# A change to a kernel

A Trainium2 kernel in raw Bass. Each change is traced through the code before it is run; then its result is given, and at the end why.

## The inputs

The reference program's inputs, by name, type and shape:

~~~text
x: float32 [3125, 256]
src: int32 [50000]
dst: int32 [50000]
L0_gnn_weight1: float32 [256, 256]
L1_gnn_eps: float32 []
L1_gnn_W1: float32 [256, 512]
L1_gnn_b1: float32 [512]
L1_gnn_g1: float32 [512]
L1_gnn_beta1: float32 [512]
L1_gnn_W2: float32 [512, 1024]
L1_gnn_b2: float32 [1024]
L1_gnn_g2: float32 [1024]
L1_gnn_beta2: float32 [1024]
L1_gnn_W3: float32 [1024, 512]
L1_gnn_b3: float32 [512]
L1_gnn_g3: float32 [512]
L1_gnn_beta3: float32 [512]
L1_gnn_W4: float32 [512, 256]
L1_gnn_b4: float32 [256]
~~~

## The kernel

This version passes the check below. Parts that the changes do not touch are left out, as marked.

~~~python
import concourse.bass as bass
from concourse import mybir
from contextlib import ExitStack
def gnn_two_layer_program(nc, x, src, dst, W0, eps, W1, b1, g1, be1, W2, b2, g2, be2, W3, b3, g3, be3, W4, b4, out):
    f32, f32r, f16, i32 = mybir.dt.float32, mybir.dt.float32r, mybir.dt.float16, mybir.dt.int32
    ALU, ACT, AX = mybir.AluOpType, mybir.ActivationFunctionType, mybir.AxisListType
    N, D = x.shape
    E = src.shape[0]
    P = 128
    FULL = N // P
    REST = N - FULL * P
    NT = FULL + 1
    CW = 512
    QT = CW // P
    NC = FULL // QT
    TW = 64
    EP = 98
    ET = 4
    ROW = ET * P
    TILES = EP * ET
    EFULL = E // ROW
    ELEFT = E - EFULL * ROW
    WIN = 14
    KEYS = NT * WIN
    AW = 3168
    AW32 = AW // 2
    EDGE_HI = N - 20
    BANKS = 8
    RING = 8
    NWIN = (NC * CW + TW) // WIN
    SLOTS = 4
    UNSPLIT = 2.0 ** -11
    SPLIT = 2.0 ** 11
    LN_EPS = BN_EPS = 1e-5
    FAR = 1.0e6
    H1, H2, H3 = W1.shape[1], W2.shape[1], W3.shape[1]
    DK, K1, K2, K3 = D // P, H1 // P, H2 // P, H3 // P
    STATS = NC + 2
    ctx = ExitStack()
    with ctx:
        def sb(stack, name, shape, dt):
            return stack.enter_context(nc.sbuf_tensor(name, shape, dt))
        def sem(name):
            return ctx.enter_context(nc.semaphore(name))
        ident = sb(ctx, "ident", [P, P], f32)
        ident16 = sb(ctx, "ident16", [P, P], f16)
# ... lines 47 to 49 left out
        epsc = sb(ctx, "epsc", [P, 6], f32)
        w0 = sb(ctx, "w0", [P, DK, D], f32)
        b4row = sb(ctx, "b4row", [P, D], f32)
        bias = {1: sb(ctx, "bias1", [P, K1], f32), 2: sb(ctx, "bias2", [P, K2], f32), 3: sb(ctx, "bias3", [P, K3], f32)}
        gamma = {1: sb(ctx, "gamma1", [P, K1], f32), 2: sb(ctx, "gamma2", [P, K2], f32), 3: sb(ctx, "gamma3", [P, K3], f32)}
        beta = {1: sb(ctx, "beta1t", [P, K1], f32), 2: sb(ctx, "beta2t", [P, K2], f32), 3: sb(ctx, "beta3t", [P, K3], f32)}
        stats = sb(ctx, "stats", [P, K2, STATS, 6], f32)
# ... lines 57 to 60 left out
        ln_st = sb(ctx, "ln_st", [P, NT, 6], f32)
        ln_mv = sb(ctx, "ln_mv", [P, NT, 2], f32)
        ln_tmp = sb(ctx, "ln_tmp", [P, 4, NT], f32)
# ... lines 64 to 67 left out
        counts = sb(graph, "counts", [P, NT, AW], f16)
        feat = sb(graph, "feat", [P, NT, 2 * D], f16)
        build = ExitStack()
# ... lines 71 to 76 left out
        t_key = sb(build, "t_key", [P, TILES], f32)
        t_b = sb(build, "t_b", [P, TILES], f32)
        t_carry = sb(build, "t_carry", [P, TILES], f32)
        t_a16 = sb(build, "t_a16", [P, TILES], f32)
        t_dst = sb(build, "t_dst", [P, TILES], f32)
        base_i = sb(build, "base_i", [1, TILES // 4 + 4, 8], i32)
        build.close()
        conv = ExitStack()
        xt = sb(conv, "xt", [P, QT, D], f32)
        hp = sb(conv, "hp", [P, QT, D], f32)
        hl = sb(conv, "hl", [P, QT, 2 * D], f16)
        u = sb(conv, "u", [P, DK, CW], f32)
        w1 = sb(conv, "w1", [P, DK, H1], f32)
# ... lines 90 to 116 left out
        ps = [ctx.enter_context(nc.psum_tensor(f"ps{i}", [P, CW], f32)) for i in range(8)]
        base_dram = nc.dram_tensor("base_dram", (2, TILES), f32, kind="Internal").ap()
        feat_dram = nc.dram_tensor("feat_dram", (NT * P, 2 * D), f16, kind="Internal").ap()
        x1_dram = nc.dram_tensor("x1_dram", (NT * P, D), f32, kind="Internal").ap()
        tiled = {n: a.rearrange("(t p) d -> p t d", p=P) for n, a in
                 (("feat", feat_dram), ("x1", x1_dram), ("x", x[0:FULL * P, :]), ("out", out[0:FULL * P, :]))}
        c32 = counts[:, :, :].bitcast(f32)
        ci32 = counts[:, :, :].bitcast(i32)
        XC = 1280
        xs = c32[:, :, XC:XC + D]
        O = WIN
        def edges(row):
            return c32[0:EP, row, O:O + ROW]
        def edges_i(row):
            return ci32[0:EP, row, O:O + ROW]
        base_rows = base_i[:, :, :].rearrange("p g t -> p (g t)")
        SRC, DST, AI, BI, AF, BF, DF = range(7)
# ... lines 134 to 138 left out
        def z(k, c, w=CW):
            if w == CW:
                return c32[:, 2 * k:2 * k + 2, bass.ds(c * (CW // 2), CW // 2)]
            return c32[:, 2 * k:2 * k + 2, NC * CW // 2:NC * CW // 2 + TW // 2]
        def two(ap, w):
            return ap.rearrange("p (a b) -> p a b", a=2)
        pads_set, edges_in, pool_ready = sem("pads_set"), sem("edges_in"), sem("pool_ready")
        x_in = [sem(f"x_in{g}") for g in range(5)]
        consts_in, eps_in = sem("consts_in"), sem("eps_in")
        dve_step, act_step, pool_step = sem("dve_step"), sem("act_step"), sem("pool_step")
        nat_ready, lohi_ready, lohi_out, rows_in = sem("nat_ready"), sem("lohi_ready"), sem("lohi_out"), sem("rows_in")
        transposed, tables_ready = sem("transposed"), sem("tables_ready")
        ln_var, ln_sd, ln_norm, ln_relu, feat_ready = sem("ln_var"), sem("ln_sd"), sem("ln_norm"), sem("ln_relu"), sem("feat_ready")
        self_ready = sem("self_ready")
        onehots, counts_done, window_out = sem("onehots"), sem("counts_done"), sem("window_out")
        g_step, g_onehots, g_used, g_window = sem("g_step"), sem("g_onehots"), sem("g_used"), sem("g_window")
        built = sem("built")
        agg = {l: sem(f"agg{l}") for l in (0, 1)}
        u_out = {l: sem(f"u_out{l}") for l in (0, 1)}
        lin = {l: sem(f"lin{l}") for l in (0, 1)}
        x1_done, x_tile_in, l0_step, var0, sd0, norm0 = (sem(n) for n in ("x1_done", "x_tile_in", "l0_step", "var0", "sd0", "norm0"))
        relu0, hi0, lo0, x1b_done, x1_out, feat_out = (sem(n) for n in ("relu0", "hi0", "lo0", "x1b_done", "x1_out", "feat_out"))
        tail_clear = sem("tail_clear")
        feat_in = [sem(f"feat_in{g}") for g in range(5)]
# ... lines 163 to 178 left out
        def wait_apart(eng, semaphore, value):
            eng.wait_ge(semaphore, value)
            eng.sem_inc(waits_apart, 1)
        POOL_SETUP = 10
        KIN = {2: K1, 3: K2, 4: K3}
        MOUT = {2: K2, 3: K3, 4: QT}
        xgroups = [(0, 6), (6, 12), (12, 18), (18, 24), (24, 25)]
        block = ctx.enter_context(nc.Block())
        @block.sync
        def _(sp):
# ... lines 189 to 197 left out
            sp.wait_ge(pool_ready, POOL_SETUP)
            sp.dma_start(base_b[:, 0:TILES], base_dram[0, :].partition_broadcast(P)).then_inc(rows_in, 16)
            sp.dma_start(high_r, base_dram[1:2, :]).then_inc(rows_in, 16)
            sp.sem_inc(x1_out, 16)
            sp.sem_inc(feat_out, 16)
            sp.wait_ge(built, 2)
            sp.dma_start(w1[:, :, :], W1.rearrange("(k p) n -> p k n", p=P)).then_inc(w1_in, 16)
            def load_x(c):
                sp.wait_ge(x1_out, 16 * c + 16)
                sp.dma_start(xt[:, :, :], tiled["x"][:, bass.ds(c * QT, QT), :]).then_inc(x_tile_in, 16)
            def store(c):
                sp.wait_ge(x1b_done, c + 1)
                sp.dma_start(tiled["x1"][:, bass.ds(c * QT, QT), :], xt[:, :, :]).then_inc(x1_out, 16)
                sp.wait_ge(lo0, c + 1)
                sp.dma_start(tiled["feat"][:, bass.ds(c * QT, QT), :], hl[:, :, :]).then_inc(feat_out, 16)
            with sp.Fori(0, NC) as c:
                load_x(c)
                store(c)
            sp.wait_ge(tail_clear, 1)
            sp.dma_start(xt[0:REST, 0, :], x[FULL * P:N, :]).then_inc(x_tile_in, 16)
            sp.wait_ge(x1b_done, NC + 1)
            sp.dma_start(x1_dram[FULL * P:FULL * P + TW, :], xt[0:TW, 0, :]).then_inc(x1_out, 16)
            sp.wait_ge(lo0, NC + 1)
            sp.dma_start(feat_dram[FULL * P:FULL * P + TW, :], hl[0:TW, 0, :]).then_inc(feat_out, 16)
            sp.wait_ge(feat_out, 16 * (NC + 2))
            sp.wait_ge(agg[0], 2 * (NC + 1))
            for g, (a, b) in enumerate(xgroups[:4]):
                sp.dma_start(feat[:, a:b, :], tiled["feat"][:, a:b, :]).then_inc(feat_in[g], 16)
            sp.dma_start(feat[0:TW, FULL, :], feat_dram[FULL * P:FULL * P + TW, :]).then_inc(feat_in[4], 16)
            sp.wait_ge(agg[1], 2 * (NC + 1))
            for k in range(K1):
                sp.dma_start(raw_w[2][:, k, :], W2[k * P:(k + 1) * P, :]).then_inc(w2_in[k], 16)
            sp.dma_start(raw_w[3][:, :, :], W3.rearrange("(k p) n -> p k n", p=P)).then_inc(w3_in, 16)
            sp.dma_start(w4[:, :, :], W4.rearrange("(k p) n -> p k n", p=P)).then_inc(w4_in, 16)
# ... lines 232 to 234 left out
            def x1_load(c, b, lead):
                sp.dma_start(x1t[:, b, :, :], tiled["x1"][:, bass.ds(c * QT, QT), :]).then_inc(x1_in[b], 16)
            sp.wait_ge(bn_ready[2], 1)
            x1_load(0, 0, 0)
            x1_load(1, 1, 0)
            with sp.Fori(0, NC // 2 - 1) as j:
                for b in range(2):
                    c = 2 * j + b
                    sp.wait_ge(o_done, QT * (c + 3))
                    sp.dma_start(tiled["out"][:, bass.ds(c * QT, QT), :], ot[:, b, :, :]).then_inc(o_sent[b], 16)
                    x1_load(c + 2, b, 0)
            for b in range(2):
                c = NC - 2 + b
                sp.wait_ge(o_done, QT * (c + 3))
                sp.dma_start(tiled["out"][:, c * QT:(c + 1) * QT, :], ot[:, b, :, :]).then_inc(o_sent[b], 16)
                if b == 0:
                    sp.dma_start(x1t[0:TW, 0, 0, :], x1_dram[FULL * P:FULL * P + TW, :]).then_inc(x1_in[0], 16)
            sp.wait_ge(o_done, QT * (NC + 2) + 1)
            sp.dma_start(out[FULL * P:N, :], ot[0:REST, 0, 0, :]).then_inc(o_sent[0], 16)
            sp.wait_ge(o_sent[0], 16 * (NC // 2 + 2))
            sp.wait_ge(o_sent[1], 16 * (NC // 2 + 1))
        @block.gpsimd
        def _(pool):
            pool.memset(edges_i(SRC), P * NT).then_inc(pads_set, 1)
            pool.memset(edges_i(DST), N - 1).then_inc(pads_set, 1)
            pool.memset(xs[:, FULL, :], 0.0).then_inc(pool_ready, 1)
            pool.memset(ident[:, :], 0.0).then_inc(pool_ready, 1)
            pool.memset(zero16[:, :], 0.0).then_inc(pool_ready, 1)
            pool.iota(iota_key[:, :], [[1, KEYS]], base=0, channel_multiplier=0, allow_small_or_imprecise_dtypes=True).then_inc(pool_ready, 1)
            pool.iota(iota_b[:, :], [[1, P]], base=0, channel_multiplier=0, allow_small_or_imprecise_dtypes=True).then_inc(pool_ready, 1)
            pool.iota(iota_a[:, :], [[WIN, NT]], base=0, channel_multiplier=0, allow_small_or_imprecise_dtypes=True).then_inc(pool_ready, 1)
            pool.wait_ge(pool_ready, 6)
            pool.affine_select(out=ident[:, :], in_=ident[:, :], compare_op=ALU.not_equal, fill=1.0,
                               base=0, pattern=[[-1, P]], channel_multiplier=1).then_inc(pool_ready, 1)
            pool.wait_ge(pool_ready, 7)
            pool.tensor_copy(ident16[:, :], ident[:, :]).then_inc(pool_ready, 1)
            pool.memset(counts[:, :, 0:WIN], 0.0).then_inc(pool_ready, 1)
            pool.memset(counts[:, :, EDGE_HI:AW], 0.0).then_inc(pool_ready, 1)
            pool.wait_ge(consts_in, 16 * 10)
            def add_b4(c, q, p):
                pool.wait_ge(relu0, c + 1)
                pool.tensor_tensor(xt[0:p, 0:q, :], xt[0:p, 0:q, :], b4row[0:p, :].unsqueeze(1).to_broadcast([p, q, D]),
                                   ALU.add).then_inc(x1b_done, 1)
            with pool.Fori(0, NC) as c:
                add_b4(c, QT, P)
            add_b4(NC, 1, TW)
            pool.wait_ge(w3_in, 16)
            for k in range(K2):
                pool.tensor_copy(hi_w[3][:, k, :], raw_w[3][:, k, :]).then_inc(w_hi[3], 1)
                pool.wait_ge(w_hi[3], k + 1)
                pool.tensor_tensor(lo_w[3][:, k, :], raw_w[3][:, k, :], hi_w[3][:, k, :], ALU.subtract).then_inc(w_lo[3], 1)
        @block.scalar
        def _(act):
            for g, (a, b) in enumerate(xgroups[:4]):
                act.dma_start(xs[:, a:b, :], tiled["x"][:, a:b, :]).then_inc(x_in[g], 16)
            act.wait_ge(pool_ready, 1)
            act.dma_start(xs[0:REST, FULL, :], x[FULL * P:N, :]).then_inc(x_in[4], 16)
            act.dma_start(w0[:, :, :], W0.rearrange("(k p) n -> p k n", p=P)).then_inc(consts_in, 16)
            with nc.allow_non_contiguous_dma(reason="channel vectors, one value per partition"):
                for l, (b_, g_, be_) in {1: (b1, g1, be1), 2: (b2, g2, be2), 3: (b3, g3, be3)}.items():
                    for t, a in ((bias[l], b_), (gamma[l], g_), (beta[l], be_)):
                        act.dma_start(t[:, :], a.rearrange("(k p) -> p k", p=P)).then_inc(consts_in, 16)
                act.dma_start(b4row[:, :], b4.partition_broadcast(P)).then_inc(eps_in, 16)
                act.dma_start(epsc[:, 0:1], eps.partition_broadcast(P)).then_inc(eps_in, 16)
            act.wait_ge(ln_var, 1)
            act.activation(ln_tmp[:, 1, :], ln_tmp[:, 0, :], ACT.Sqrt).then_inc(ln_sd, 1)
            act.wait_ge(ln_norm, 1)
            n = 0
            for g in range(5):
                for s in range(5 * g, 5 * g + 5):
                    n += 1
                    act.activation(xs[:, s, :], xs[:, s, :], ACT.Relu, bias=ln_tmp[:, 3, s:s + 1], scale=ln_tmp[:, 2, s:s + 1]).then_inc(act_step, 1)
                act.wait_ge(act_step, n)
                act.activation(feat[:, 5 * g:5 * g + 5, 0:D], xs[:, 5 * g:5 * g + 5, :], ACT.Copy).then_inc(ln_relu, 1)
            act.sem_inc(window_out, 2 * BANKS)
            act.sem_inc(g_window, 1)
            act.wait_ge(tables_ready, 1)
            slow = act.value_load(flag_i[0:1, 0:1])
            with act.If(slow > 0):
                with act.Fori(0, NWIN) as w:
                    wait_apart(act, g_used, (w + 1) * TILES + RING)
                    act.activation(counts[:, :, bass.ds(w * WIN, WIN)], ps[0][:, 0:KEYS].rearrange("p (a w) -> p a w", w=WIN),
                                   ACT.Copy).then_inc(g_window, 1)
            with act.Else():
                with act.Fori(0, 2 * TILES, 2 * RING) as i:
                    for t0 in range(0, RING, 4):
                        _, firsts = nc.values_load_multi_w_load_instructions(
                            base_rows[0:1, bass.ds(i + 2 * t0, 4)], engines=(mybir.EngineType.Activation,), min_val=0, max_val=N - 1,
                            skip_runtime_bounds_check_because="a dst of the edge list")
                        for t, first in zip(range(t0, t0 + 4), firsts):
                            if t % 2 == 0:
                                wait_apart(act, counts_done, i + 2 * t + 4 + 2 * RING)
                            for n, (a0, a1) in enumerate(((0, NT // 2), (NT // 2, NT))):
                                act.wait_ge(window_out, i + 2 * t + 2 * BANKS - 1 + n)
                                act.activation(counts[:, a0:a1, bass.ds(first, WIN)],
                                               ps[t % BANKS][:, a0 * WIN:a1 * WIN].rearrange("p (a w) -> p a w", w=WIN),
                                               ACT.Copy).then_inc(window_out, 1)
            def sd_relu(c, q, p):
                act.wait_ge(var0, c + 1)
                act.activation(ln_tmp[0:p, 1, 0:q], ln_tmp[0:p, 0, 0:q], ACT.Sqrt).then_inc(sd0, 1)
                act.wait_ge(norm0, c + 1)
                for t in range(q):
                    ins = act.activation(hp[0:p, t, :], xt[0:p, t, :], ACT.Relu, bias=ln_tmp[0:p, 3, t:t + 1], scale=ln_tmp[0:p, 2, t:t + 1])
                ins.then_inc(relu0, 1)
                act.wait_ge(feat_out, 16 * c + 16)
                act.wait_ge(relu0, c + 1)
                act.activation(hl[0:p, 0:q, 0:D], hp[0:p, 0:q, :], ACT.Copy).then_inc(hi0, 1)
            with act.Fori(0, NC) as c:
                sd_relu(c, QT, P)
# ... lines 344 to 346 left out
            def z1_out(c, w):
                for m in range(K1):
                    wait_apart(act, lin[1], K1 * c + m + 1 + K1)
                    act.activation(z(m, c, w), two(ps[m][:, 0:w], w), ACT.Identity, bias=bias[1][:, m:m + 1]).then_inc(z_out[1], 1)
            with act.Fori(0, NC) as c:
                z1_out(c, CW)
            z1_out(NC, TW)
            def bn_root(l, m):
                act.wait_ge(bn_var[l], 1)
                act.activation(bn_tmp[:, 1, 0:m], bn_tmp[:, 0, 0:m], ACT.Sqrt).then_inc(bn_sd[l], 1)
                if l == 1:
                    for k in range(K1):
                        act.wait_ge(w2_in[k], 16)
                        act.activation(hi_w[2][:, k, :], raw_w[2][:, k, :], ACT.Copy).then_inc(w_hi[2], 1)
                act.wait_ge(bn_ready[l], 1)
            def exp_relu(l, c, w):
                for k in range(KIN[l]):
                    wait_apart(act, er_used[l], KIN[l] * c + k + 1)
                    act.activation(two(e_buf[:, k % 2, 0:w], w), z(k, c, w), ACT.Exp, bias=bn_shift[:, k:k + 1], scale=bn_scale[:, k:k + 1])
                    act.activation(two(r_buf[:, k % 2, 0:w], w), z(k, c, w), ACT.Relu, bias=bn_shift[:, k:k + 1], scale=bn_scale[:, k:k + 1]).then_inc(er[l], 1)
            def z_store(l, c, w, ms, bank):
                for m in ms:
                    if m == MOUT[l] - 1:
                        wait_apart(act, act_used[l], KIN[l] * (c + 1) + SLOTS)
                    else:
                        wait_apart(act, prod[l], (MOUT[l] - 1) * c + m + 1)
                    act.activation(z(m, c, w), two(ps[bank + m][:, 0:w], w), ACT.Identity, bias=bias[l][:, m:m + 1]).then_inc(z_out[l], 1)
            HALF = K2 // 2
            bn_root(1, K1)
# ... lines 376 to 402 left out
        def _(dve):
            steps = [0]
            def done(ins):
                steps[0] += 1
                ins.then_inc(dve_step, 1)
                dve.wait_ge(dve_step, steps[0])
            def mark(ins):
                steps[0] += 1
                ins.then_inc(dve_step, 1)
            def sync():
                dve.wait_ge(dve_step, steps[0])
            dve.wait_ge(edges_in, 16 * 6)
# ... lines 415 to 417 left out
            sync()
            dve.tensor_scalar(edges(AF), edges_i(AI), float(WIN), None, ALU.mult).then_inc(nat_ready, 1)
            dve.tensor_copy(edges(BF), edges_i(BI)).then_inc(nat_ready, 1)
            by_tile = edges(DF).rearrange("p (j e) -> p j e", e=P)
            dve.tensor_reduce(lohi[:, 0, :], by_tile, AX.X, ALU.min).then_inc(lohi_ready, 1)
            dve.tensor_reduce(lohi[:, 1, :], by_tile, AX.X, ALU.max).then_inc(lohi_ready, 1)
            for g, (a, b) in enumerate(xgroups):
                dve.wait_ge(x_in[g], 16)
                for s in range(a, b):
                    mark(dve.bn_stats(ln_st[:, s, :], xs[:, s, :]))
            sync()
            for s in range(NT):
                mark(dve.bn_aggr(ln_mv[:, s, :], ln_st[:, s, :]))
            sync()
            dve.tensor_scalar(ln_tmp[:, 0, :], ln_mv[:, :, 1], LN_EPS, None, ALU.add).then_inc(ln_var, 1)
            dve.wait_ge(transposed, 3)
            for bank, t in ((0, t_a16), (1, t_b), (2, t_dst)):
                mark(dve.tensor_copy(t[:, :].rearrange("q (p j) -> q j p", j=ET), ps[bank][:, 0:TILES].rearrange("q (j p) -> q j p", j=ET)))
            dve.wait_ge(ln_sd, 1)
            done(dve.reciprocal(ln_tmp[:, 2, :], ln_tmp[:, 1, :]))
            done(dve.tensor_scalar(ln_tmp[:, 2, :], ln_tmp[:, 2, :], SPLIT, None, ALU.mult))
            dve.scalar_tensor_tensor(ln_tmp[:, 3, :], ln_mv[:, :, 0], -1.0, ln_tmp[:, 2, :], op0=ALU.mult, op1=ALU.mult).then_inc(ln_norm, 1)
            dve.wait_ge(rows_in, 32)
            mark(dve.memset(base_b[:, TILES:TILES + 1], FAR))
            mark(dve.tensor_copy(base_i[:, 0:TILES // 4, 0:4], base_b[0:1, 0:TILES].rearrange("p (g t) -> p g t", t=4)))
            mark(dve.tensor_tensor(rel_t, t_dst[:, :], base_b[:, 0:TILES], ALU.subtract))
            mark(dve.memset(bad, 0.0))
            sync()
# ... lines 446 to 459 left out
            sync()
            done(dve.tensor_scalar(bad[:, 2, 0:TILES - 1], bad[:, 2, 0:TILES - 1], 1.0, None, ALU.is_lt))
            done(dve.tensor_reduce(flag_f[:, :], bad, AX.XY, ALU.add))
            done(dve.tensor_copy(flag_i[:, :], flag_f[:, :]))
            dve.memset(flag_f[:, :], 0.0).then_inc(tables_ready, 1)
            for g in range(5):
                dve.wait_ge(ln_relu, g + 1)
                dve.tensor_tensor(feat[:, 5 * g:5 * g + 5, D:2 * D], xs[:, 5 * g:5 * g + 5, :], feat[:, 5 * g:5 * g + 5, 0:D],
                                  ALU.subtract).then_inc(feat_ready, 1)
            dve.wait_ge(eps_in, 32)
            done(dve.tensor_scalar(epsc[:, 1:2], epsc[:, 0:1], 1.0, None, ALU.add))
            done(dve.tensor_scalar(self_hi[:, :], ident16[:, :], epsc[:, 1:2], None, ALU.mult))
            done(dve.scalar_tensor_tensor(self_lo[:, :], ident16[:, :], epsc[:, 1:2], self_hi[:, :], op0=ALU.mult, op1=ALU.subtract))
            dve.memset(epsc[:, 2:3], 0.0).then_inc(self_ready, 1)
            slow = dve.value_load(flag_i[0:1, 0:1])
            def one_hots(i, half, before, used, ready, carry):
                t0 = 4 * half
                if carry:
                    dve.wait_ge(used, 2 * (i * RING + t0 + 4))
                else:
                    dve.wait_ge(used, before + i * RING + t0 + 4)
                dve.tensor_tensor(oh_b[:, t0:t0 + 4, :], iota_b[:, :].unsqueeze(1).to_broadcast([P, 4, P]),
                                  t_b[:, bass.ds(i * RING + t0, 4)].unsqueeze(2).to_broadcast([P, 4, P]), ALU.is_equal)
                if carry:
                    dve.tensor_tensor(oh_carry[:, t0:t0 + 4, :], iota_a[:, :].unsqueeze(1).to_broadcast([P, 4, NT]),
                                      t_carry[:, bass.ds(i * RING + t0, 4)].unsqueeze(2).to_broadcast([P, 4, NT]), ALU.is_equal)
                for t in range(t0, t0 + 4):
                    dve.tensor_scalar(oh_key[:, t, :], iota_key[:, :], t_key[:, bass.ds(i * RING + t, 1)], None, ALU.is_equal).then_inc(ready, 1)
            with dve.If(slow > 0):
                GS = 6
                with dve.Fori(0, NWIN) as w:
                    dve.wait_ge(g_used, w * TILES + RING)
                    dve.tensor_scalar(t_carry[:, :], t_dst[:, :], 0.0, None, ALU.is_ge).then_inc(g_step, 1)
                    dve.tensor_tensor(t_key[:, :], t_a16[:, :], t_dst[:, :], ALU.add).then_inc(g_step, 1)
                    dve.wait_ge(g_step, w * GS + 2)
                    dve.scalar_tensor_tensor(t_carry[:, :], t_dst[:, :], float(WIN), t_carry[:, :], op0=ALU.is_lt, op1=ALU.mult).then_inc(g_step, 1)
                    dve.wait_ge(g_step, w * GS + 3)
                    dve.scalar_tensor_tensor(t_key[:, :], t_key[:, :], 1.0, t_carry[:, :], op0=ALU.add, op1=ALU.mult).then_inc(g_step, 1)
                    dve.wait_ge(g_step, w * GS + 4)
                    dve.tensor_scalar(t_key[:, :], t_key[:, :], -1.0, None, ALU.add).then_inc(g_step, 1)
                    dve.tensor_scalar(t_dst[:, :], t_dst[:, :], float(-WIN), None, ALU.add).then_inc(g_step, 1)
                    wait_apart(dve, g_step, w * GS + 6)
                    with dve.Fori(0, TILES // RING) as i:
                        for half in range(2):
                            one_hots(i, half, w * TILES, g_used, g_onehots, False)
            with dve.Else():
                with dve.Fori(0, TILES // RING) as i:
                    for half in range(2):
                        one_hots(i, half, 0, counts_done, onehots, True)
            dve.sem_inc(u_out[0], 2)
            dve.sem_inc(u_out[1], 2)
            dve.sem_inc(x1_done, QT)
            dve.sem_inc(stat_done[1], K1)
            def u_half(l, f, c, w):
                dve.wait_ge(lin[l], (QT if l == 0 else K1) * (c + 1))
                dve.wait_ge(agg[l], 2 * c + f + 1)
                dve.tensor_scalar(u[:, f, 0:w], ps[6 + f][:, 0:w], UNSPLIT, None, ALU.mult).then_inc(u_out[l], 1)
            dve.wait_ge(built, 1)
            S0 = 4
            def x1_norm(c, q, p):
                dve.wait_ge(x_tile_in, 16 * c + 16)
                for t in range(q):
                    dve.wait_ge(lin[0], QT * c + t + 1 + QT)
                    dve.scalar_tensor_tensor(xt[0:p, t, :], ps[t][0:p, 0:D], 0.0, xt[0:p, t, :], op0=ALU.max, op1=ALU.add).then_inc(x1_done, 1)
                dve.wait_ge(x1_done, QT * c + q + QT)
                for t in range(q):
                    ins = dve.bn_stats(ln_st[0:p, t, :], xt[0:p, t, :])
                ins.then_inc(l0_step, 1)
                wait_apart(dve, l0_step, S0 * c + 1)
                for t in range(q):
                    ins = dve.bn_aggr(ln_mv[0:p, t, :], ln_st[0:p, t, :])
                ins.then_inc(l0_step, 1)
                dve.wait_ge(l0_step, S0 * c + 2)
                dve.tensor_scalar(ln_tmp[0:p, 0, 0:q], ln_mv[0:p, 0:q, 1], LN_EPS, None, ALU.add).then_inc(var0, 1)
                dve.wait_ge(sd0, c + 1)
                dve.reciprocal(ln_tmp[0:p, 2, 0:q], ln_tmp[0:p, 1, 0:q]).then_inc(l0_step, 1)
                dve.wait_ge(l0_step, S0 * c + 3)
                dve.tensor_scalar(ln_tmp[0:p, 2, 0:q], ln_tmp[0:p, 2, 0:q], SPLIT, None, ALU.mult).then_inc(l0_step, 1)
                dve.wait_ge(l0_step, S0 * c + 4)
                dve.scalar_tensor_tensor(ln_tmp[0:p, 3, 0:q], ln_mv[0:p, 0:q, 0], -1.0, ln_tmp[0:p, 2, 0:q], op0=ALU.mult, op1=ALU.mult).then_inc(norm0, 1)
                dve.wait_ge(hi0, c + 1)
                dve.tensor_tensor(hl[0:p, 0:q, D:2 * D], hp[0:p, 0:q, :], hl[0:p, 0:q, 0:D], ALU.subtract).then_inc(lo0, 1)
            u_half(0, 0, 0, CW)
            u_half(0, 1, 0, CW)
# ... lines 544 to 553 left out
            def z_stats(l, c, w, ms, credit):
                for m in ms:
                    dve.wait_ge(z_out[l], credit + len_m[l] * c + m + 1)
                    if w == CW:
                        dve.bn_stats(stats[:, m, bass.ds(c, 1), :], z(m, c, w)).then_inc(stat_done[l], 1)
                    else:
                        tail = z(m, c, w)
                        dve.bn_stats(stats[:, m, NC, :], tail[:, 0, 0:TW // 2])
                        dve.bn_stats(stats[:, m, NC + 1, :], tail[:, 1, 0:REST - TW // 2]).then_inc(stat_done[l], 1)
            len_m = {1: K1, 2: K2, 3: K3}
            def bn_finish(l, m, credit):
                dve.wait_ge(stat_done[l], credit + m * (NC + 1))
                for t in range(m):
                    mark(dve.bn_aggr(bn_mv[:, t, :], stats[:, t, :, :].rearrange("p c s -> p (c s)")))
                sync()
                dve.tensor_scalar(bn_tmp[:, 0, 0:m], bn_mv[:, 0:m, 1], BN_EPS, None, ALU.add).then_inc(bn_var[l], 1)
                dve.wait_ge(bn_sd[l], 1)
                done(dve.reciprocal(bn_tmp[:, 2, 0:m], bn_tmp[:, 1, 0:m]))
                done(dve.tensor_tensor(bn_scale[:, 0:m], bn_tmp[:, 2, 0:m], gamma[l][:, 0:m], ALU.mult))
                done(dve.tensor_tensor(bn_tmp[:, 3, 0:m], bn_mv[:, 0:m, 0], bn_scale[:, 0:m], ALU.mult))
                dve.tensor_tensor(bn_shift[:, 0:m], beta[l][:, 0:m], bn_tmp[:, 3, 0:m], ALU.subtract).then_inc(bn_ready[l], 1)
            u_half(1, 0, 0, CW)
            u_half(1, 1, 0, CW)
# ... lines 577 to 586 left out
            def elu(l, c, w, split_weights=False):
                K = KIN[l]
                ring = K3 if l == 4 else SLOTS
                for k in range(K):
                    if split_weights:
                        dve.wait_ge(w_hi[2], k + 1)
                        dve.tensor_tensor(lo_w[2][:, k, :], raw_w[2][:, k, :], hi_w[2][:, k, :], ALU.subtract).then_inc(w_lo[2], 1)
                    dve.wait_ge(er[l], K * c + k + 1)
                    dve.scalar_tensor_tensor(t_buf[:, k % 2, 0:w], e_buf[:, k % 2, 0:w], 1.0, r_buf[:, k % 2, 0:w],
                                             op0=ALU.min, op1=ALU.add).then_inc(er_used[l], 1)
                    dve.wait_ge(act_used[l], K * c + k + 1)
                    dve.wait_ge(er_used[l], K * c + k + 1 + 2)
                    if l == 4:
                        dve.tensor_scalar(act_in[:, k, 0:w], t_buf[:, k % 2, 0:w], -1.0, None, ALU.add).then_inc(act_ready[l], 1)
                    else:
                        hi = act_hi[:, k % ring, 0:w]
                        dve.tensor_scalar(hi, t_buf[:, k % 2, 0:w], -1.0, None, ALU.add).then_inc(hi_ready[l], 1)
                        dve.wait_ge(hi_ready[l], K * c + k + 1)
                        dve.scalar_tensor_tensor(act_lo[:, k % ring, 0:w], t_buf[:, k % 2, 0:w], -1.0, hi,
                                                 op0=ALU.add, op1=ALU.subtract).then_inc(act_ready[l], 1)
            for l in (2, 3, 4):
                dve.sem_inc(er_used[l], 2)
            dve.sem_inc(o_done, 2 * QT)
            HALF = K2 // 2
# ... lines 611 to 628 left out
            def add_x1(c, b, n, p, q):
                dve.wait_ge(x1_in[b], 16 * n + 16)
                dve.wait_ge(o_sent[b], 16 * n + 16)
                for t in range(q):
                    if t == QT - 1:
                        dve.wait_ge(act_used[4], K3 * (c + 2))
                    elif q == 1:
                        dve.wait_ge(act_used[4], K3 * (c + 2))
                    else:
                        dve.wait_ge(prod[4], (QT - 1) * c + t + 1)
                    dve.tensor_tensor(ot[0:p, b, t, :], ps[4 * b + t][0:p, 0:D], x1t[0:p, b, t, :], ALU.add).then_inc(o_done, 1)
            elu(4, 0, CW)
            with dve.Fori(0, NC // 2 - 1) as j:
# ... lines 642 to 650 left out
        def _(pe):
# ... lines 652 to 662 left out
            def open_bank(bank):
                pe.matmul(ps[bank][:, 0:KEYS], zero16[:, :], iota_key[:, :], start=True, stop=False, skip_group_check=True)
            with pe.If(slow > 0):
                with pe.Fori(0, NWIN) as w:
                    pe.wait_ge(g_window, w + 1)
                    open_bank(0)
                    with pe.Fori(0, TILES // RING) as i:
                        for t in range(RING):
                            pe.wait_ge(g_onehots, w * TILES + i * RING + t + 1)
                            pe.matmul(ps[0][:, 0:KEYS], oh_b[:, t, :], oh_key[:, t, :], start=False, stop=True,
                                      skip_group_check=True).then_inc(g_used, 1)
                pe.wait_ge(g_window, NWIN + 1)
            with pe.Else():
                open_bank(0)
                with pe.Fori(0, TILES // RING) as i:
                    for t in range(RING):
                        if t % 2 == 0:
                            pe.wait_ge(onehots, i * RING + t + 2)
                            pe.wait_ge(window_out, 2 * (i * RING + t) + 6)
                        pe.matmul(ps[t % BANKS][:, 0:KEYS], oh_b[:, t, :], oh_key[:, t, :], start=False, stop=True,
# ... lines 683 to 717 left out
            def linear0(c, w):
                pe.wait_ge(u_out[0], 2 * c + 4)
                for q in range(max(1, w // P)):
                    p = min(P, w)
                    pe.wait_ge(x1_done, QT * c + q + 1)
                    for k in range(DK):
                        ins = pe.matmul(ps[q][0:p, 0:D], u[:, k, q * P:q * P + p], w0[:, k, :], start=(k == 0), stop=(k == DK - 1))
                    ins.then_inc(lin[0], 1)
            def linear1(c, w):
                pe.wait_ge(u_out[1], 2 * c + 4)
                for m in range(K1):
                    pe.wait_ge(z_out[1], K1 * c + m + 1)
                    for k in range(DK):
                        ins = pe.matmul(ps[m][:, 0:w], w1[:, k, m * P:(m + 1) * P], u[:, k, 0:w], start=(k == 0), stop=(k == DK - 1))
                    ins.then_inc(lin[1], 1)
# ... lines 733 to 750 left out
            def dense_chunk(l, c, w, ms, bank, first=False):
                K, M = KIN[l], MOUT[l]
# ... lines 753 to 767 left out
            def out_chunk(c, w, b, n):
                K = K3
# ... lines 770 to 801 left out
_INS = ['x', 'src', 'dst', 'L0_gnn_weight1', 'L1_gnn_eps', 'L1_gnn_W1', 'L1_gnn_b1', 'L1_gnn_g1', 'L1_gnn_beta1',
        'L1_gnn_W2', 'L1_gnn_b2', 'L1_gnn_g2', 'L1_gnn_beta2', 'L1_gnn_W3', 'L1_gnn_b3', 'L1_gnn_g3', 'L1_gnn_beta3',
        'L1_gnn_W4', 'L1_gnn_b4']
def kernel(**inputs):
# ... lines 806 to 811 left out
    for name in _INS:
        a = _np.ascontiguousarray(inputs[name])
        arrays[f"in_{name}_dram"] = a
        args.append(nc.dram_tensor(f"in_{name}_dram", a.shape, _mybir.dt.from_np(a.dtype), kind="ExternalInput").ap())
    args.append(nc.dram_tensor("out_0_dram", inputs["x"].shape, _mybir.dt.float32, kind="ExternalOutput").ap())
# ... lines 817 to 820 left out
~~~

## The check

Each version is built for the chip and then run in the instruction-level simulator with its race detector on. The run must end, and the outputs must be finite and agree with the reference within bounds. A version can fail by a data race, a semaphore race, a deadlock, NaN or inf, wrong values, a read of memory that it has not written, or a refusal by the build. The simulator fills memory that was never written with NaN and refuses most reads of bytes that still belong to an earlier tile.

## Change 1, to the kernel above

~~~diff
--- before.py
+++ after.py
@@ -27,6 +27,8 @@
     EDGE_HI = N - 20
     BANKS = 8
     RING = 8
+    LN_STEP = 8
+    X_READ = 20
     NWIN = (NC * CW + TW) // WIN
     SLOTS = 4
     UNSPLIT = 2.0 ** -11
@@ -80,6 +82,7 @@
         t_a16 = sb(build, "t_a16", [P, TILES], f32)
         t_dst = sb(build, "t_dst", [P, TILES], f32)
         base_i = sb(build, "base_i", [1, TILES // 4 + 4, 8], i32)
+        diag = sb(build, "diag", [P, P], f32)
         build.close()
         conv = ExitStack()
         xt = sb(conv, "xt", [P, QT, D], f32)
@@ -124,6 +127,7 @@
         ci32 = counts[:, :, :].bitcast(i32)
         XC = 1280
         xs = c32[:, :, XC:XC + D]
+        assert (X_READ * RING + 1) * WIN + WIN <= 2 * XC
         O = WIN
         def edges(row):
             return c32[0:EP, row, O:O + ROW]
@@ -148,7 +152,8 @@
         dve_step, act_step, pool_step = sem("dve_step"), sem("act_step"), sem("pool_step")
         nat_ready, lohi_ready, lohi_out, rows_in = sem("nat_ready"), sem("lohi_ready"), sem("lohi_out"), sem("rows_in")
         transposed, tables_ready = sem("transposed"), sem("tables_ready")
-        ln_var, ln_sd, ln_norm, ln_relu, feat_ready = sem("ln_var"), sem("ln_sd"), sem("ln_norm"), sem("ln_relu"), sem("feat_ready")
+        ln_stat, ln_aggr, ln_inv, ln_y, ln_hi, self_step = (sem(n) for n in ("ln_stat", "ln_aggr", "ln_inv", "ln_y", "ln_hi", "self_step"))
+        ln_var, ln_sd, ln_norm, feat_ready = sem("ln_var"), sem("ln_sd"), sem("ln_norm"), sem("feat_ready")
         self_ready = sem("self_ready")
         onehots, counts_done, window_out = sem("onehots"), sem("counts_done"), sem("window_out")
         g_step, g_onehots, g_used, g_window = sem("g_step"), sem("g_onehots"), sem("g_used"), sem("g_window")
@@ -201,6 +206,7 @@
             sp.sem_inc(x1_out, 16)
             sp.sem_inc(feat_out, 16)
             sp.wait_ge(built, 2)
+            sp.wait_ge(self_ready, 1)
             sp.dma_start(w1[:, :, :], W1.rearrange("(k p) n -> p k n", p=P)).then_inc(w1_in, 16)
             def load_x(c):
                 sp.wait_ge(x1_out, 16 * c + 16)
@@ -215,14 +221,15 @@
                 store(c)
             sp.wait_ge(tail_clear, 1)
             sp.dma_start(xt[0:REST, 0, :], x[FULL * P:N, :]).then_inc(x_tile_in, 16)
+            sp.wait_ge(agg[0], 2 * (NC + 1))
+            sp.wait_ge(feat_out, 16 * (NC + 1))
+            for g, (a, b) in enumerate(xgroups[:4]):
+                sp.dma_start(feat[:, a:b, :], tiled["feat"][:, a:b, :]).then_inc(feat_in[g], 16)
             sp.wait_ge(x1b_done, NC + 1)
             sp.dma_start(x1_dram[FULL * P:FULL * P + TW, :], xt[0:TW, 0, :]).then_inc(x1_out, 16)
             sp.wait_ge(lo0, NC + 1)
             sp.dma_start(feat_dram[FULL * P:FULL * P + TW, :], hl[0:TW, 0, :]).then_inc(feat_out, 16)
             sp.wait_ge(feat_out, 16 * (NC + 2))
-            sp.wait_ge(agg[0], 2 * (NC + 1))
-            for g, (a, b) in enumerate(xgroups[:4]):
-                sp.dma_start(feat[:, a:b, :], tiled["feat"][:, a:b, :]).then_inc(feat_in[g], 16)
             sp.dma_start(feat[0:TW, FULL, :], feat_dram[FULL * P:FULL * P + TW, :]).then_inc(feat_in[4], 16)
             sp.wait_ge(agg[1], 2 * (NC + 1))
             for k in range(K1):
@@ -270,6 +277,25 @@
             pool.tensor_copy(ident16[:, :], ident[:, :]).then_inc(pool_ready, 1)
             pool.memset(counts[:, :, 0:WIN], 0.0).then_inc(pool_ready, 1)
             pool.memset(counts[:, :, EDGE_HI:AW], 0.0).then_inc(pool_ready, 1)
+            pool.wait_ge(eps_in, 32)
+            pool.tensor_scalar(epsc[:, 1:2], epsc[:, 0:1], 1.0, None, ALU.add).then_inc(self_step, 1)
+            pool.wait_ge(self_step, 1)
+            pool.tensor_scalar(diag[:, :], ident[:, :], epsc[:, 1:2], None, ALU.mult).then_inc(self_step, 1)
+            pool.wait_ge(self_step, 2)
+            pool.tensor_copy(self_hi[:, :], diag[:, :]).then_inc(self_step, 1)
+            pool.wait_ge(self_step, 3)
+            pool.tensor_tensor(self_lo[:, :], diag[:, :], self_hi[:, :], ALU.subtract).then_inc(self_ready, 1)
+            pool.wait_ge(ln_norm, 1)
+            for s in range(NT):
+                pool.tensor_scalar(xs[:, s, :], xs[:, s, :], ln_tmp[:, 2, s:s + 1], ln_tmp[:, 3, s:s + 1], ALU.mult, ALU.add).then_inc(ln_y, 1)
+            for g in range(5):
+                five = slice(5 * g, 5 * g + 5)
+                pool.wait_ge(ln_y, 5 * g + 5)
+                pool.tensor_scalar(xs[:, five, :], xs[:, five, :], 0.0, None, ALU.max).then_inc(ln_hi, 1)
+                pool.wait_ge(ln_hi, 2 * g + 1)
+                pool.tensor_copy(feat[:, five, 0:D], xs[:, five, :]).then_inc(ln_hi, 1)
+                pool.wait_ge(ln_hi, 2 * g + 2)
+                pool.tensor_tensor(feat[:, five, D:2 * D], xs[:, five, :], feat[:, five, 0:D], ALU.subtract).then_inc(feat_ready, 1)
             pool.wait_ge(consts_in, 16 * 10)
             def add_b4(c, q, p):
                 pool.wait_ge(relu0, c + 1)
@@ -296,39 +322,37 @@
                         act.dma_start(t[:, :], a.rearrange("(k p) -> p k", p=P)).then_inc(consts_in, 16)
                 act.dma_start(b4row[:, :], b4.partition_broadcast(P)).then_inc(eps_in, 16)
                 act.dma_start(epsc[:, 0:1], eps.partition_broadcast(P)).then_inc(eps_in, 16)
-            act.wait_ge(ln_var, 1)
-            act.activation(ln_tmp[:, 1, :], ln_tmp[:, 0, :], ACT.Sqrt).then_inc(ln_sd, 1)
-            act.wait_ge(ln_norm, 1)
-            n = 0
-            for g in range(5):
-                for s in range(5 * g, 5 * g + 5):
-                    n += 1
-                    act.activation(xs[:, s, :], xs[:, s, :], ACT.Relu, bias=ln_tmp[:, 3, s:s + 1], scale=ln_tmp[:, 2, s:s + 1]).then_inc(act_step, 1)
-                act.wait_ge(act_step, n)
-                act.activation(feat[:, 5 * g:5 * g + 5, 0:D], xs[:, 5 * g:5 * g + 5, :], ACT.Copy).then_inc(ln_relu, 1)
+            def ln_root():
+                act.wait_ge(ln_var, 1)
+                act.activation(ln_tmp[:, 1, :], ln_tmp[:, 0, :], ACT.Sqrt).then_inc(ln_sd, 1)
             act.sem_inc(window_out, 2 * BANKS)
             act.sem_inc(g_window, 1)
             act.wait_ge(tables_ready, 1)
             slow = act.value_load(flag_i[0:1, 0:1])
             with act.If(slow > 0):
+                ln_root()
                 with act.Fori(0, NWIN) as w:
                     wait_apart(act, g_used, (w + 1) * TILES + RING)
                     act.activation(counts[:, :, bass.ds(w * WIN, WIN)], ps[0][:, 0:KEYS].rearrange("p (a w) -> p a w", w=WIN),
                                    ACT.Copy).then_inc(g_window, 1)
             with act.Else():
-                with act.Fori(0, 2 * TILES, 2 * RING) as i:
-                    for t0 in range(0, RING, 4):
-                        _, firsts = nc.values_load_multi_w_load_instructions(
-                            base_rows[0:1, bass.ds(i + 2 * t0, 4)], engines=(mybir.EngineType.Activation,), min_val=0, max_val=N - 1,
-                            skip_runtime_bounds_check_because="a dst of the edge list")
-                        for t, first in zip(range(t0, t0 + 4), firsts):
-                            if t % 2 == 0:
-                                wait_apart(act, counts_done, i + 2 * t + 4 + 2 * RING)
-                            for n, (a0, a1) in enumerate(((0, NT // 2), (NT // 2, NT))):
-                                act.wait_ge(window_out, i + 2 * t + 2 * BANKS - 1 + n)
-                                act.activation(counts[:, a0:a1, bass.ds(first, WIN)],
-                                               ps[t % BANKS][:, a0 * WIN:a1 * WIN].rearrange("p (a w) -> p a w", w=WIN),
-                                               ACT.Copy).then_inc(window_out, 1)
+                def copy_loop(start, end):
+                    with act.Fori(2 * RING * start, 2 * RING * end, 2 * RING) as i:
+                        for t0 in range(0, RING, 4):
+                            _, firsts = nc.values_load_multi_w_load_instructions(
+                                base_rows[0:1, bass.ds(i + 2 * t0, 4)], engines=(mybir.EngineType.Activation,), min_val=0, max_val=N - 1,
+                                skip_runtime_bounds_check_because="a dst of the edge list")
+                            for t, first in zip(range(t0, t0 + 4), firsts):
+                                if t % 2 == 0:
+                                    wait_apart(act, counts_done, i + 2 * t + 4 + 2 * RING)
+                                for n, (a0, a1) in enumerate(((0, NT // 2), (NT // 2, NT))):
+                                    act.wait_ge(window_out, i + 2 * t + 2 * BANKS - 1 + n)
+                                    act.activation(counts[:, a0:a1, bass.ds(first, WIN)],
+                                                   ps[t % BANKS][:, a0 * WIN:a1 * WIN].rearrange("p (a w) -> p a w", w=WIN),
+                                                   ACT.Copy).then_inc(window_out, 1)
+                copy_loop(0, LN_STEP)
+                ln_root()
+                copy_loop(LN_STEP, TILES // RING)
             def sd_relu(c, q, p):
                 act.wait_ge(var0, c + 1)
                 act.activation(ln_tmp[0:p, 1, 0:q], ln_tmp[0:p, 0, 0:q], ACT.Sqrt).then_inc(sd0, 1)
@@ -421,22 +445,9 @@
             by_tile = edges(DF).rearrange("p (j e) -> p j e", e=P)
             dve.tensor_reduce(lohi[:, 0, :], by_tile, AX.X, ALU.min).then_inc(lohi_ready, 1)
             dve.tensor_reduce(lohi[:, 1, :], by_tile, AX.X, ALU.max).then_inc(lohi_ready, 1)
-            for g, (a, b) in enumerate(xgroups):
-                dve.wait_ge(x_in[g], 16)
-                for s in range(a, b):
-                    mark(dve.bn_stats(ln_st[:, s, :], xs[:, s, :]))
-            sync()
-            for s in range(NT):
-                mark(dve.bn_aggr(ln_mv[:, s, :], ln_st[:, s, :]))
-            sync()
-            dve.tensor_scalar(ln_tmp[:, 0, :], ln_mv[:, :, 1], LN_EPS, None, ALU.add).then_inc(ln_var, 1)
             dve.wait_ge(transposed, 3)
             for bank, t in ((0, t_a16), (1, t_b), (2, t_dst)):
                 mark(dve.tensor_copy(t[:, :].rearrange("q (p j) -> q j p", j=ET), ps[bank][:, 0:TILES].rearrange("q (j p) -> q j p", j=ET)))
-            dve.wait_ge(ln_sd, 1)
-            done(dve.reciprocal(ln_tmp[:, 2, :], ln_tmp[:, 1, :]))
-            done(dve.tensor_scalar(ln_tmp[:, 2, :], ln_tmp[:, 2, :], SPLIT, None, ALU.mult))
-            dve.scalar_tensor_tensor(ln_tmp[:, 3, :], ln_mv[:, :, 0], -1.0, ln_tmp[:, 2, :], op0=ALU.mult, op1=ALU.mult).then_inc(ln_norm, 1)
             dve.wait_ge(rows_in, 32)
             mark(dve.memset(base_b[:, TILES:TILES + 1], FAR))
             mark(dve.tensor_copy(base_i[:, 0:TILES // 4, 0:4], base_b[0:1, 0:TILES].rearrange("p (g t) -> p g t", t=4)))
@@ -463,14 +474,20 @@
             done(dve.tensor_copy(flag_i[:, :], flag_f[:, :]))
             dve.memset(flag_f[:, :], 0.0).then_inc(tables_ready, 1)
             for g in range(5):
-                dve.wait_ge(ln_relu, g + 1)
-                dve.tensor_tensor(feat[:, 5 * g:5 * g + 5, D:2 * D], xs[:, 5 * g:5 * g + 5, :], feat[:, 5 * g:5 * g + 5, 0:D],
-                                  ALU.subtract).then_inc(feat_ready, 1)
-            dve.wait_ge(eps_in, 32)
-            done(dve.tensor_scalar(epsc[:, 1:2], epsc[:, 0:1], 1.0, None, ALU.add))
-            done(dve.tensor_scalar(self_hi[:, :], ident16[:, :], epsc[:, 1:2], None, ALU.mult))
-            done(dve.scalar_tensor_tensor(self_lo[:, :], ident16[:, :], epsc[:, 1:2], self_hi[:, :], op0=ALU.mult, op1=ALU.subtract))
-            dve.memset(epsc[:, 2:3], 0.0).then_inc(self_ready, 1)
+                dve.wait_ge(x_in[g], 16)
+            def ln_variance():
+                dve.wait_ge(ln_stat, NT)
+                for s in range(NT):
+                    dve.bn_aggr(ln_mv[:, s, :], ln_st[:, s, :]).then_inc(ln_aggr, 1)
+                dve.wait_ge(ln_aggr, NT)
+                dve.tensor_scalar(ln_tmp[:, 0, :], ln_mv[:, :, 1], LN_EPS, None, ALU.add).then_inc(ln_var, 1)
+            def ln_scale_shift():
+                dve.wait_ge(ln_sd, 1)
+                dve.reciprocal(ln_tmp[:, 2, :], ln_tmp[:, 1, :]).then_inc(ln_inv, 1)
+                dve.wait_ge(ln_inv, 1)
+                dve.tensor_scalar(ln_tmp[:, 2, :], ln_tmp[:, 2, :], SPLIT, None, ALU.mult).then_inc(ln_inv, 1)
+                dve.wait_ge(ln_inv, 2)
+                dve.scalar_tensor_tensor(ln_tmp[:, 3, :], ln_mv[:, :, 0], -1.0, ln_tmp[:, 2, :], op0=ALU.mult, op1=ALU.mult).then_inc(ln_norm, 1)
             slow = dve.value_load(flag_i[0:1, 0:1])
             def one_hots(i, half, before, used, ready, carry):
                 t0 = 4 * half
@@ -486,6 +503,11 @@
                 for t in range(t0, t0 + 4):
                     dve.tensor_scalar(oh_key[:, t, :], iota_key[:, :], t_key[:, bass.ds(i * RING + t, 1)], None, ALU.is_equal).then_inc(ready, 1)
             with dve.If(slow > 0):
+                for s in range(NT):
+                    dve.bn_stats(ln_st[:, s, :], xs[:, s, :]).then_inc(ln_stat, 1)
+                ln_variance()
+                ln_scale_shift()
+                dve.wait_ge(feat_ready, 5)
                 GS = 6
                 with dve.Fori(0, NWIN) as w:
                     dve.wait_ge(g_used, w * TILES + RING)
@@ -503,9 +525,21 @@
                         for half in range(2):
                             one_hots(i, half, w * TILES, g_used, g_onehots, False)
             with dve.Else():
-                with dve.Fori(0, TILES // RING) as i:
-                    for half in range(2):
-                        one_hots(i, half, 0, counts_done, onehots, True)
+                def one_hot_loop(start, end, stats=0):
+                    with dve.Fori(start, end) as i:
+                        for half in range(2):
+                            one_hots(i, half, 0, counts_done, onehots, True)
+                        for n in range(stats):
+                            s = bass.ds(stats * i + n, 1)
+                            dve.bn_stats(ln_st[:, s, :], xs[:, s, :]).then_inc(ln_stat, 1)
+                one_hot_loop(0, LN_STEP, stats=NT // LN_STEP)
+                dve.bn_stats(ln_st[:, FULL, :], xs[:, FULL, :]).then_inc(ln_stat, 1)
+                ln_variance()
+                one_hot_loop(LN_STEP, LN_STEP + 2)
+                ln_scale_shift()
+                one_hot_loop(LN_STEP + 2, X_READ)
+                dve.wait_ge(feat_ready, 5)
+                one_hot_loop(X_READ, TILES // RING)
             dve.sem_inc(u_out[0], 2)
             dve.sem_inc(u_out[1], 2)
             dve.sem_inc(x1_done, QT)
@@ -515,6 +549,7 @@
                 dve.wait_ge(agg[l], 2 * c + f + 1)
                 dve.tensor_scalar(u[:, f, 0:w], ps[6 + f][:, 0:w], UNSPLIT, None, ALU.mult).then_inc(u_out[l], 1)
             dve.wait_ge(built, 1)
+            dve.wait_ge(self_ready, 1)
             S0 = 4
             def x1_norm(c, q, p):
                 dve.wait_ge(x_tile_in, 16 * c + 16)
~~~

### Trace

1. The hunks, in order.
- Constants `LN_STEP = 8`, `X_READ = 20`.
- SBUF `diag` [P, P] f32 in `build`.
- An assert over window columns.
- Semaphores: `ln_relu` goes; `ln_stat`, `ln_aggr`, `ln_inv`, `ln_y`, `ln_hi`, `self_step` come.
- SP: a `self_ready` wait before the `w1` load; the `feat` reloads for four groups move ahead of the tail stores.
- Pool: builds `self_hi`/`self_lo` and does the layer norm apply on `xs` and the split into `feat`.
- ACT: ReLU and copy work removed; `ln_root` placed between two `copy_loop` parts.
- DVE: the LN block removed from before and after the three `t_*` copies; the `feat` low half and self block removed; `bn_stats` placed in the one-hot loop, with `ln_variance`, `ln_scale_shift` and a `feat_ready` wait between loop parts; a `self_ready` wait before conv.

2. Assert and trip counts. `NT` is 25 (the groups end at 25), `KEYS` 350, `TILES` 392, so 49 ring trips. (20*8+1)*14+14 = 2268 <= 2560. The parts 0-8, 8-10, 10-20, 20-49 cover all 49. `NT // LN_STEP` = 3, so s = 3i+n gives 0..2 at i=0, 12..14 at i=4 and 21..23 at i=7; `FULL` = 24 follows. That makes 25 increments of `ln_stat`, as waited for.

3. `diag` shares bytes with conv tensors. Can a conv write land before Pool has read it? SP waits `self_ready` before `w1` and before the first `xt` load; DVE waits it before its conv work; ACT's `hp` writes follow `norm0` from DVE. The last read of `diag` carries the `self_ready` increment, so these writes come after. It adds 512 bytes to `build`; the other build tensors are partly unprinted, so no total can be formed.

4. Pool self block. `epsc[:, 0:1]` is covered by `eps_in` 32, `ident` by the earlier `pool_ready` 7 wait for its inputs, and the `affine_select` result by that same 7. Each later step waits `self_step` 1, 2, 3. All operands are SBUF, so Pool may use them. The value is ident*(1+eps), hi in f16 and lo as the remainder, as before.

5. Pool LN apply. `ln_norm` comes after every `bn_stats` read of `xs` (`ln_stat` 25 gates `ln_var`, which gates `ln_sd`). The scale and shift are in `ln_tmp[:, 2]` and `[:, 3]`; row 2 is waited by `ln_inv` 2 before row 3 is formed. The Trainium skill, on GPSIMD, says that consecutive Pool instructions are no barrier between cores; Pool's waits on `ln_y` and `ln_hi` cover that.

6. Do ACT's windows reach `xs` while it is still in use? `xs` is f16 columns 2560..3071. Before `feat_ready` 5, DVE has issued one-hots for tiles 0..159 only. With a first base of at most 14 and steps of at most 14, the last window ends by 2254. The check on bases is in left-out lines; the assert bounds the intended case. Copies for tile 160 and on follow DVE's wait through `onehots` and `counts_done`. On the slow path `feat_ready` 5 is waited before any one-hot.

7. Deadlock question over the split loops. ACT copies 64 tiles, which need one-hots 0..63 only: PE at tile 62 waits `onehots` 64. DVE's last half of trip 7 waits `counts_done` 128, that is 56 tiles with the 16 credit. DVE then gives `ln_var` before trips 8 and 9, so ACT passes `ln_root` and goes on to tile 64. Trip 9, second half, waits 160, or 72 tiles; PE at tile 70 waits `window_out` 146, reachable once ACT copies tile 64. `ln_sd` comes after tile 63, before `ln_scale_shift` needs it. Pool waits on nothing in the loops apart from `ln_norm`. No cycle appears.

8. SP reorder. `feat` groups 0..3 are reloaded after `agg[0]` reaches 2*(NC+1), with `feat_out` at 16*(NC+1) covering the six chunk stores plus credit. The tail store and its load keep their waits. `aggregate` is partly left out; the printed count is the full layer-0 count as before, and only the 24 full tiles are read here.

9. Removed DVE block, with its waits. Before the change the order was: three `mark(dve.tensor_copy(t...))`, `wait_ge(ln_sd, 1)`, then `done(dve.reciprocal(...))`, and another `done`. `done` waits `dve_step` for all steps so far, so the three `t_*` copies were complete before anything later.

10. What now stands between the `t_dst` write and its next read? The new order is: `mark(dve.tensor_copy(t...))` for `t_a16`, `t_b`, `t_dst`; `dve.wait_ge(rows_in, 32)`; `mark(memset(base_b[:, TILES:TILES + 1]))`; `mark(tensor_copy(base_i...))`; `mark(dve.tensor_tensor(rel_t, t_dst[:, :], base_b[:, 0:TILES], ALU.subtract))`. `mark` increments and never waits. The first `sync()` comes after `memset(bad, 0.0)`, behind the read.

11. Could `rows_in` supply the order? It is raised by SP's two DMAs from `base_dram`, which SP issues after `pool_ready` 10. The printed producers of that chain do not include the `t_*` copies. The `transposed` wait is in front of the copies. So no wait takes in the completion of the `t_dst` copy before `tensor_tensor` reads all 392 columns.

12. Does program order on the Vector queue close it? The Trainium skill says the DRAIN does not make a same-engine read-after-write safe and that a semaphore is needed; it measured one intervening op to hide the effect, and two stand here, so the chip value may be right. As ordering it is still absent. The kernel itself waits at such places: `ln_inv` 1 and 2 in the new block, `l0_step` 3 and 4 in `x1_norm`, `done` on the flag chain. A race detector that orders same-engine pairs by semaphore would report `t_dst`.

13. Remaining places. `ln_tmp` rows 2 and 3 are rewritten in conv after `feat_ready` 5, which follows Pool's reads. `bn_aggr` reads `ln_st` after `ln_stat` 25. `b4row` is now covered directly by `eps_in` 32.

14. Weighing. The loop split, the `xs` window bound and the Pool chain hold. The `t_dst` read, met early on every schedule, has lost the wait that `done(dve.reciprocal(...))` gave it. The forecast is a data race at that read of `t_dst`; the remaining doubt is whether the detector treats Vector program order as enough.

Verdict before the run: it fails with a data race (chance of passing: 13 in 100).

### Result

The version failed with a data race.

~~~text
RaceCondition: Single-core race (core 0)
READ(t_dst) without proper synchronization with prior op WRITE(t_dst) which is DVE instruction #10, but this READ is only synchronized with DVE instructions through #7.
Prior Instruction I-1574 : DVE TensorCopy out=[dt.float32@t_dst_set:[[392, 128], [1, 4], [4, 98]]] in=[dt.float32@ps2_set:[[512, 128], [1, 392]]]  update:S[dve_step]++1
Current Instruction I-1578 : DVE TensorTensor out=[dt.float32@counts_set+23774:[[39600, 128], [1, 392]]] in=[dt.float32@t_dst_set:[[392, 128], [1, 392]], dt.float32@counts_set+22190:[[39600, 128], [1, 392]]] op=AluOpType.subtract  update:S[dve_step]++1
~~~

## Trying a fix

Steps 10 to 12 found it: I-1574 is the `t_dst` copy, DVE #10, and I-1578 is the `rel_t` subtraction, ordered only through #7. A `sync()` ahead of the `rows_in` wait restores the lost completion wait for all three `t_*` copies.

~~~diff
--- before.py
+++ after.py
@@ -449,4 +449,5 @@
             for bank, t in ((0, t_a16), (1, t_b), (2, t_dst)):
                 mark(dve.tensor_copy(t[:, :].rearrange("q (p j) -> q j p", j=ET), ps[bank][:, 0:TILES].rearrange("q (j p) -> q j p", j=ET)))
+            sync()
             dve.wait_ge(rows_in, 32)
             mark(dve.memset(base_b[:, TILES:TILES + 1], FAR))
~~~

`sync()` waits for every `dve_step` increment marked so far, the last being the `t_dst` copy, so the subtraction is ordered behind it. The copies themselves wait only on earlier work, so no cycle is added, and neither a count nor a space total changes. The doubt is a later fault that this early race hid, in the split loops, the Pool chain on `xs`, or the bytes of `diag`. Chance of passing: 77 in 100.

The patched version passed the check.

The run confirms the order: the reported read no longer races, and the check found nothing further in the split loops, the Pool chain or the reuse of `diag`, none of which was tested alone; the patched version was not run on a chip. The patch cures the fault and keeps the change whole. Placed ahead of the `rows_in` wait, it also orders the `base_b` memset and the `base_i` copy behind the three copies, as `done(dve.reciprocal(...))` did before the change.

## Why change 1 failed

The rule that decides is the race detector's, as its message shows: program order on the Vector engine does not make a read after a write safe, so the read needs a wait or an explicit drain that takes in the write's completion. Before the change, `done(dve.reciprocal(...))` gave that wait, because `done` waits for every step marked so far. On a chip, two intervening DVE ops may hide the stale read, so harm there is unclear.

The trace in hindsight. The forecast was right, and steps 9 to 11 decided it. The message confirms step 11, that `rows_in` gives no order over the copies. The doubt in steps 12 and 14, whether the detector accepts Vector program order, is settled: it does not. Step 7 rested partly on unprinted PE lines, and step 6 on unprinted base checks. The patched version adds only the one `sync()` and passed, so the check found no fault in the loop split, the `xs` bound or the Pool chain.

To carry over. When a block is moved away from a Vector instruction stream, list the completion waits inside it and check each earlier `mark`-only write against its next read. A wait on another semaphore helps only if its increment can come only after that write has completed.
